# Group norm, local attention, modulated deformable 3x3 convolution, with residuals

A Trainium2 kernel in Tile, and a series of changes to it. Each change is traced through the code, then its result is given.

For each image, `attention` works through eight 512-pixel chunks held in `image` and adds its projection back; `prepare` then normalizes the result, writes it as row-pair entries into a DRAM table and lets `positions` compute sampling indices `idx` and corner weights `wt`. The main loop consumes 288 blocks per image: a Pool indirect DMA fetches two neighbouring entries for 128 pixels, ScalarE and VectorE combine the four corners, and TensorE transposes the sum and multiplies it by `w_conv`. `fronts` cuts the first half into steps, 144 for every image but the last, and a `while` line on `done` interleaves them with the half-slots of the main loop. PE, Activation, DVE and Pool keep the order of the code under `tc.manual_schedule`. Semaphore waits come from tracked tile accesses and from slot release, with ten `"g"` slots for gathers and four `"idx"` and `"wt"` slots.

## The inputs

The reference program's inputs, by name, type and shape:

~~~text
x: float32 [8, 256, 64, 64]
L0_conv_w_qkv: float32 [768, 256]
L0_conv_w_kg: float32 [36, 192]
L0_conv_b_kg: float32 [36]
L0_conv_alpha: float32 []
L0_conv_beta: float32 []
L0_conv_w_proj: float32 [256, 256]
L1_conv_w_off: float32 [27, 256, 3, 3]
L1_conv_b_off: float32 [27]
L1_conv_w: float32 [256, 256, 3, 3]
~~~

## The kernel

This version passes the check below.

~~~python
from contextlib import ExitStack
import numpy as np
import concourse.bass as bass
import concourse.tile as tile
from concourse import mybir
from concourse._compat import with_exitstack
F32 = mybir.dt.float32
I32 = mybir.dt.int32
AF = mybir.ActivationFunctionType
ALU = mybir.AluOpType
AX = mybir.AxisListType
PSUM = bass.MemoryType.PSUM
DRAM = bass.MemoryType.DRAM
P = 128
C = 256
NT = C // P
H = W = 64
L = H * W
WP = W + 2
R = 8
N = R * W
NB = N // P
NC = H // R
KK = 9
HEADS = 4
NOM = 27
ENTRIES = (H + 2) * WP + 1
ES = 2 * C
T = 8
KT = T + 2
NK = KT * KT
TC = W // T
NH = 2
GROUP = 8
EPS = 1e-5
SLOTS = NC * KK
BLOCKS = SLOTS * NB
SUM_AHEAD = 6
SCALE_AHEAD = SUM_AHEAD + 2
GATHERS = 10
LEAD = SUM_AHEAD + GATHERS
STEPS = 2 * SLOTS
STEPS_AHEAD = 12
STEPS_FIRST = 7 + 1
@with_exitstack
def preact_kernel(ctx: ExitStack, tc: tile.TileContext, a: dict, out: bass.AP):
    nc = tc.nc
    x = a["x"]
    B = x.shape[0]
    const = ctx.enter_context(tc.tile_pool(name="const", bufs=1))
    dram = ctx.enter_context(tc.tile_pool(name="dram", bufs=1, space=DRAM))
    image = const.tile([P, NT, L], F32, tag="x", name="x")
    kept = [dram.tile([P, NT, L], F32, tag=f"x1{i}", name=f"x1{i}") for i in range(2)]
    sources = x.rearrange("b (t p) l -> b p t l", p=P)
    def load_chunk(b, c, queue=nc.sync):
        s = slice(c * N, (c + 1) * N)
        queue.dma_start(image[:, :, s], sources[b][:, :, s])
    def const_tile(name, shape, queue=nc.scalar):
        t = const.tile(shape, F32, tag=name, name=name)
        queue.dma_start(t, a[name])
        return t
    for c in (0, 2, 4, 6, 7):
        load_chunk(0, c)
    gp = ctx.enter_context(tc.tile_pool(name="gp", bufs=GATHERS))
    w_qkv = [gp.tile([96, 4, C], F32, tag="g", name=f"w_qkv{i}") for i in range(2)]
    for i in range(2):
        nc.scalar.dma_start(w_qkv[i], a["w_qkv"][:, 4 * i : 4 * i + 4, :])
    w_kgT = gp.tile([96, 8, KK], F32, tag="g", name="w_kgT")
    nc.scalar.dma_start(w_kgT, a["w_kgT"])
    for c in (1, 3, 5):
        load_chunk(0, c, nc.scalar)
    alpha = const_tile("alpha", [P, 1])
    gmat = const_tile("gmat", [P, P])
    bkg = const_tile("bkg", [P, 1])
    w_qkvT = const_tile("w_qkvT", [P, NT, 3 * C])
    ident = const_tile("ident", [P, P])
    near_k = const_tile("near_k", [P, NK])
    spread = const_tile("spread", [P, NK], nc.sync)
    near = const_tile("near", [NK, T * T], nc.sync)
    turn_y = const_tile("turn_y", [P, 3, KK], nc.sync)
    turn_x = const_tile("turn_x", [P, 3, 3], nc.sync)
    beta = const_tile("beta", [P, 1], nc.sync)
    w_projT = const_tile("w_projT", [P, NT, C], nc.sync)
    w_off = const_tile("w_off", [P, NT, KK, 32], nc.sync)
    b_off = const_tile("b_off", [P, 1], nc.sync)
    base = const_tile("base", [P, NC * NB, 2 * KK], nc.sync)
    eps = const.tile([P, 1], F32, tag="eps", name="eps")
    nc.vector.memset(eps, EPS)
    one = const.tile([P, 1], F32, name="one")
    nc.vector.memset(one, 1.0)
    wts2 = []
    for i in range(2):
        t = const.tile([P, NB, HEADS, 32], F32, tag=f"wts{i}", name=f"wts{i}")
        nc.vector.memset(t, 0.0)
        wts2.append(t)
    xns = [const.tile([P, NT, R + 2, WP], F32, tag=f"xn{i}", name=f"xn{i}") for i in range(3)]
    for t in xns:
        nc.gpsimd.memset(t, 0.0)
    kt = const.tile([P, NT, R + 2, WP], F32, tag="k", name="k")
    vt = const.tile([P, NT, TC, KT, KT], F32, tag="v", name="v")
    nc.gpsimd.memset(kt, 0.0)
    nc.gpsimd.memset(vt, 0.0)
    w_effT = const.tile([P, NT, P // 2], F32, tag="w_effT", name="w_effT")
    nc.vector.memset(w_effT, 0.0)
    zero = gp.tile([P, 2 * ES], F32, tag="g", name="zero")
    nc.vector.memset(zero, 0.0)
    tables = []
    for i in range(min(2, B)):
        t = dram.tile([ENTRIES, ES], F32, tag=f"table{i}", name=f"table{i}")
        tables.append(t)
        nc.sync.dma_start(t[:WP], zero[:WP, :ES])
        nc.sync.dma_start(
            t[WP - 1 : WP - 1 + H * WP].rearrange("(r x) e -> r (x e)", x=WP)[:, : 2 * ES],
            zero[:H],
        )
        for o in range(H * WP, ENTRIES, P):
            n = min(P, ENTRIES - o)
            nc.sync.dma_start(t[o : o + n], zero[:n, :ES])
    w_conv = const_tile("w_conv", [P, NT, KK, C], nc.sync)
    p1 = ctx.enter_context(tc.tile_pool(name="p1", bufs=1))
    p2 = ctx.enter_context(tc.tile_pool(name="p2", bufs=2))
    wp = ctx.enter_context(tc.tile_pool(name="wp", bufs=4))
    ps_a = ctx.enter_context(tc.tile_pool(name="ps_a", bufs=4, space=PSUM))
    ps_t = ctx.enter_context(tc.tile_pool(name="ps_t", bufs=2, space=PSUM))
    ps_o = ctx.enter_context(tc.tile_pool(name="ps_o", bufs=NT, space=PSUM))
    def psum_a(name):
        return ps_a.tile([P, 512], F32, tag="a", name=name)
    class Norm:
        def __init__(self, stats, name):
            self.name = name
            self.mv = mv = p1.tile([P, NT, 2], F32, tag="mv", name=f"mv_{name}")
            for ct in range(NT):
                nc.vector.bn_aggr(mv[:, ct, :], stats[:, ct].rearrange("p c s -> p (c s)"))
        def means(self):
            mv, name = self.mv, self.name
            ps = psum_a(f"gn_{name}")
            nc.tensor.matmul(ps[:, 0:NT], gmat, mv[:, :, 0], start=True, stop=True)
            self.gn = gn = p2.tile([P, 3, NT], F32, tag="gn", name=f"gn_{name}")
            nc.vector.tensor_copy(gn[:, 0, :], ps[:, 0:NT])
            self.d = d = p1.tile([P, NT], F32, tag="gnd", name=f"gnd_{name}")
            nc.vector.tensor_sub(d, mv[:, :, 0], gn[:, 0, :])
            nc.vector.tensor_mul(d, d, d)
            nc.vector.tensor_add(d, d, mv[:, :, 1])
        def ready(self):
            gn, name = self.gn, self.name
            ps = psum_a(f"gv_{name}")
            nc.tensor.matmul(ps[:, 0:NT], gmat, self.d, start=True, stop=True)
            std = p1.tile([P, NT], F32, tag="gns", name=f"gns_{name}")
            nc.scalar.activation(std, ps[:, 0:NT], AF.Sqrt, bias=eps)
            nc.vector.reciprocal(gn[:, 1, :], std)
            nc.vector.scalar_tensor_tensor(
                gn[:, 2, :], gn[:, 0, :], -1.0, gn[:, 1, :], ALU.mult, ALU.mult
            )
            return gn
    def folded():
        ps = psum_a("eff")[:, : NT * HEADS * KK].rearrange(
            "p (c h k) -> p c h k", c=NT, h=HEADS
        )
        for ct in range(NT):
            for h in range(HEADS):
                for i in range(2):
                    nc.tensor.matmul(
                        ps[:, ct, h, :],
                        w_qkv[h // 2][:, 2 * (h % 2) + i, ct * P : (ct + 1) * P],
                        w_kgT[:, 2 * h + i, :],
                        start=(i == 0),
                        stop=(i == 1),
                    )
        return ps
    def fold(ps):
        for ct in range(NT):
            nc.vector.tensor_scalar(
                w_effT[:, ct, 0 : HEADS * KK],
                ps[:, ct].rearrange("p h k -> p (h k)"),
                alpha,
                None,
                ALU.mult,
            )
        nc.vector.tensor_scalar(bkg, bkg, alpha, None, ALU.mult)
    def normed(xt, gn, c, at, above=None, cts=range(NT)):
        xn = xns[at]
        lo, hi = max(0, R * c - 1), min(H, R * c + R + 1)
        if above is not None:
            kept = 2 if c + 1 < NC else 1
            lo += kept
            nc.vector.tensor_scalar(
                xn[:, :, 0:kept, 1 : W + 1],
                xns[above][:, :, R : R + kept, 1 : W + 1],
                one,
                None,
                ALU.mult,
            )
        if c == 0 and 0 in cts:
            nc.vector.memset(xn[:, :, 0, :], 0.0)
        if c == NC - 1 and 0 in cts:
            nc.vector.memset(xn[:, :, R + 1, :], 0.0)
        even = lo + (hi - lo) // 2 * 2
        for a, b in [(lo, even)] + [(even, hi)] * (even < hi):
            o = a - (R * c - 1)
            for ct in cts:
                nc.vector.tensor_scalar(
                    xn[:, ct, o : o + b - a, 1 : W + 1],
                    xt[:, ct, a * W : b * W].rearrange("p (r w) -> p r w", w=W),
                    gn[:, 0, ct : ct + 1],
                    gn[:, 1, ct : ct + 1],
                    ALU.subtract,
                    ALU.mult,
                )
        return xn
    def strided(t, step, n, offset, size):
        ap = [list(d) for d in t.ap]
        return bass.AP(
            tensor=t.tensor, offset=t.offset + offset, ap=[ap[0], [step, n], *ap[1:-1], [1, size]]
        )
    def window(t, ct, k):
        dy, dx = divmod(k, 3)
        if ct is None:
            return t[:, :, dy : dy + R, dx : dx + W]
        return t[:, ct, dy : dy + R, dx : dx + W]
    stats0: dict = {}
    norm0: dict = {}
    def first_stats(b, c):
        if c == 0:
            stats0[b] = p2.tile([P, NT, NC, 6], F32, tag="stats0", name=f"stats0_{b}")
        for ct in range(NT):
            nc.vector.bn_stats(
                stats0[b][:, ct, c, :], image[:, ct, c * N : (c + 1) * N]
            )
        if c == NC - 1:
            norm0[b] = Norm(stats0[b], f"0_{b}")
    class Attention:
        G = NB * HEADS
        def __init__(self, b, c, xn, stats):
            self.c, self.u, self.xn, self.stats = c, f"{b}_{c}", xn, stats
            self.xt, self.b = image, b
        def q(self, m):
            if m == 0:
                self.qt = p1.tile([P, NT, N], F32, tag="q", name=f"q_{self.u}")
            ps = psum_a(f"psq_{self.u}_{m}")
            for ct in range(NT):
                nc.tensor.matmul(
                    ps,
                    w_qkvT[:, ct, m * P : (m + 1) * P],
                    window(self.xn, ct, 4),
                    start=(ct == 0),
                    stop=(ct == NT - 1),
                )
            nc.scalar.copy(
                self.qt[:, m].rearrange("p (t y x) -> p y t x", y=T, x=T),
                ps.rearrange("p (y t x) -> p y t x", y=T, x=T),
            )
        def carry_k(self):
            if self.c + 1 < NC:
                nc.scalar.copy(kt[:, :, 0:2, :], kt[:, :, R : R + 2, :])
        def carry_v(self):
            if self.c + 1 < NC:
                nc.scalar.copy(
                    vt[:, :, :, 0:2, :].rearrange("p c t y x -> p (c t) (y x)"),
                    vt[:, :, :, R : R + 2, :].rearrange("p c t y x -> p (c t) (y x)"),
                )
        def keyed(self, which, m, to):
            for lo, hi in [(0, 2)] * (self.c == 0) + [(2, R + 2)]:
                ps = psum_a(f"ps{'qkv'[which]}_{self.u}_{lo}_{m}")
                o = which * C + m * P
                for ct in range(NT):
                    nc.tensor.matmul(
                        ps[:, : (hi - lo) * W],
                        w_qkvT[:, ct, o : o + P],
                        self.xn[:, ct, lo:hi, 1 : W + 1],
                        start=(ct == 0),
                        stop=(ct == NT - 1),
                    )
                to(lo, hi, ps[:, : (hi - lo) * W].rearrange("p (r w) -> p r w", w=W))
        def k(self, m):
            self.keyed(
                1, m, lambda lo, hi, ps: nc.scalar.copy(kt[:, m, lo:hi, 1 : W + 1], ps)
            )
        def v(self, m):
            def to(lo, hi, ps):
                nc.scalar.copy(
                    vt[:, m, 1 : TC - 1, lo:hi, :], strided(ps, T, TC - 2, T - 1, KT)
                )
                nc.scalar.copy(
                    strided(vt[:, m, 0, lo:hi, :], (TC - 1) * NK - 1, 2, 1, KT - 1),
                    strided(ps, W - KT + 1, 2, 0, KT - 1),
                )
            self.keyed(2, m, to)
        def products(self, jj):
            if jj == 0:
                self.qk = p1.tile([P, NB, NT, 2, NK], F32, tag="qk", name=f"qk_{self.u}")
            qk = self.qk
            self.both = both = [psum_a(f"qk_{self.u}_{jj}_{h}") for h in range(2)]
            for ct in range(NT):
                for j in range(2):
                    for t in range(2):
                        o = 2 * (2 * jj + j) + t
                        for h in range(2):
                            r = slice(64 * h, 64 * h + 64)
                            n = (2 * j + ct) * NK
                            nc.tensor.matmul(
                                both[h][64 * t : 64 * t + 64, n : n + NK],
                                self.qt[r, ct, o * T * T : (o + 1) * T * T],
                                kt[r, ct, :, T * o : T * o + KT],
                                start=True,
                                stop=True,
                            )
            o = 4 * (jj + 1) * T * T
            holds[:] = [self.qt[:, NT - 1, o - 1 : o]]
        def masked(self, jj):
            for h in range(2):
                nc.vector.tensor_mul(
                    self.qk[:, 2 * jj : 2 * jj + 2, :, h, :],
                    self.both[h][:, : 4 * NK].rearrange("p (j c k) -> p j c k", j=2, c=NT),
                    near_k.unsqueeze(1).unsqueeze(1).to_broadcast([P, 2, NT, NK]),
                )
        def logits_1(self):
            G = self.G
            qk = self.qk.rearrange("p j c h (y x) -> p (j c h y) x", x=KT)
            by = p1.tile([P, G * KT, 3], F32, tag="tw", name=f"by_{self.u}")
            nc.vector.tensor_reduce(
                by, qk[:, :, 0:9].rearrange("p g (a x) -> p g x a", x=3), AX.X, ALU.add
            )
            nc.vector.tensor_add(by[:, :, 0], by[:, :, 0], qk[:, :, 9])
            self.by = by.rearrange("p (g y) x -> p g (y x)", y=KT)
        def logits_2(self):
            G, by = self.G, self.by
            self.lt = lt = p1.tile([P, G, KK], F32, tag="lt", name=f"lt_{self.u}")
            nc.vector.tensor_reduce(
                lt, by[:, :, 0:27].rearrange("p g (a k) -> p g k a", k=KK), AX.X, ALU.add
            )
            nc.vector.tensor_add(lt[:, :, 0:3], lt[:, :, 0:3], by[:, :, 27:30])
        def generated(self):
            ps = psum_a(f"gen_{self.u}")
            for ct in range(NT):
                nc.tensor.matmul(
                    ps[64 * ct : 64 * ct + 64, :],
                    w_effT[:, ct],
                    window(self.xn, ct, 4),
                    start=True,
                    stop=True,
                )
            self.gs = gs = p1.tile([P, N], F32, tag="gs", name=f"gs_{self.u}")
            nc.scalar.activation(
                gs.rearrange("p (t y x) -> p y t x", y=T, x=T),
                ps.rearrange("p (y t x) -> p y t x", y=T, x=T),
                AF.Identity,
                bias=bkg,
            )
        def turned(self):
            ps = psum_a(f"gt_{self.u}")
            for j in range(NB):
                nc.tensor.transpose(
                    ps[:, j * P : (j + 1) * P], self.gs[:, j * P : (j + 1) * P], ident
                )
            self.gt = ps
        def summed(self):
            ps, n = self.gt, HEADS * KK
            self.kb = kb = p1.tile([P, self.G, KK], F32, tag="kb", name=f"kb_{self.u}")
            nc.vector.tensor_reduce(
                kb.rearrange("p (j h) k -> p j (h k)", j=NB),
                ps.rearrange("p (j c k) -> p j k c", j=NB, c=NT)[:, :, 0:n],
                AX.X,
                ALU.add,
            )
        def softmax_1(self):
            G, u, lt = self.G, self.u, self.lt
            mx = p1.tile([P, G], F32, tag="mx", name=f"mx_{u}")
            nc.vector.tensor_reduce(mx, lt, AX.X, ALU.max)
            nc.vector.tensor_sub(lt, lt, mx.unsqueeze(2).to_broadcast([P, G, KK]))
            nc.scalar.activation(lt, lt, AF.Exp)
        def softmax_2(self):
            G, e = self.G, self.lt
            sm = p1.tile([P, G], F32, tag="sm", name=f"sm_{self.u}")
            nc.vector.tensor_reduce(sm, e, AX.X, ALU.add)
            nc.vector.reciprocal(sm, sm)
            nc.vector.tensor_mul(e, e, sm.unsqueeze(2).to_broadcast([P, G, KK]))
        def twisted(self):
            G, kb, u = self.G, self.kb, self.u
            tw = p1.tile([P, G, 3, KK], F32, tag="tw", name=f"tw_{u}")
            nc.vector.tensor_mul(
                tw,
                kb.unsqueeze(2).to_broadcast([P, G, 3, KK]),
                turn_y.unsqueeze(1).to_broadcast([P, G, 3, KK]),
            )
            nc.vector.tensor_reduce(
                kb.rearrange("p g (a x) -> p g a x", a=3),
                tw.rearrange("p g a (y x) -> p g a x y", y=3),
                AX.X,
                ALU.add,
            )
            tw = p1.tile([P, G * 3, 3, 3], F32, tag="tw", name=f"tx_{u}")
            nc.vector.tensor_mul(
                tw,
                kb.rearrange("p g (a x) -> p (g a) x", a=3)
                .unsqueeze(2)
                .to_broadcast([P, G * 3, 3, 3]),
                turn_x.unsqueeze(1).to_broadcast([P, G * 3, 3, 3]),
            )
            nc.vector.tensor_reduce(
                kb.rearrange("p g (a c) -> p (g a) c", c=3), tw, AX.X, ALU.add
            )
        def softmax_3(self):
            nc.vector.scalar_tensor_tensor(
                wts2[self.c % 2].rearrange("p j h k -> p (j h) k")[:, :, 0:KK],
                self.lt,
                beta,
                self.kb,
                ALU.mult,
                ALU.add,
            )
        def weights(self):
            ps = psum_a(f"w_{self.u}")
            for j in range(NB):
                nc.tensor.transpose(
                    ps[:, j * P : (j + 1) * P],
                    wts2[self.c % 2][:, j].rearrange("p h k -> p (h k)"),
                    ident,
                )
            self.wsb = p1.tile([P, N], F32, tag="gs", name=f"wsb_{self.u}")
            nc.scalar.copy(self.wsb, ps)
        def spread_weights(self):
            self.wk = []
            for h in range(HEADS):
                ps = psum_a(f"wk_{self.u}_{h}")
                nc.tensor.matmul(
                    ps[:NK],
                    spread[32 * h : 32 * h + KK],
                    self.wsb[32 * h : 32 * h + KK],
                    start=True,
                    stop=True,
                )
                wk = p2.tile([NK, N], F32, tag="wk", name=f"wk_{self.u}_{h}", bufs=HEADS)
                nc.vector.tensor_mul(
                    wk.rearrange("p (t n) -> p t n", n=T * T),
                    ps[:NK].rearrange("p (t n) -> p t n", n=T * T),
                    near.unsqueeze(1).to_broadcast([NK, TC, T * T]),
                )
                self.wk.append(wk)
        def keys(self, i):
            self.vk = p1.tile([NK, TC // NH, C], F32, tag="vk", name=f"vk_{self.u}_{i}")
            for j in range(TC // NH // 2):
                ps = psum_a(f"vk_{self.u}_{i}_{j}")
                for t in range(2):
                    o = TC // NH * i + 2 * j + t
                    for ct in range(NT):
                        nc.tensor.transpose(
                            ps[:NK, t * C + ct * P : t * C + (ct + 1) * P],
                            vt[:, ct, o].rearrange("p y x -> p (y x)"),
                            ident,
                        )
                nc.scalar.copy(
                    self.vk[:, 2 * j : 2 * j + 2, :].rearrange("p t c -> p (t c)"), ps[:NK]
                )
        def weighted(self, i):
            n = N // NH
            if i == 0:
                self.acc = p1.tile([P, NT, N], F32, tag="q", name=f"acc_{self.u}")
            av = psum_a(f"av_{self.u}_{i}").rearrange("p (m n) -> p m n", m=NT)
            for g in range(2):
                for t in range(TC // NH):
                    for h in range(2):
                        o = 64 * (2 * g + h)
                        nc.tensor.matmul(
                            av[64 * h : 64 * h + 64, g, t * T * T : (t + 1) * T * T],
                            self.vk[:, t, o : o + 64],
                            self.wk[2 * g + h][:, i * n + t * T * T : i * n + (t + 1) * T * T],
                            start=True,
                            stop=True,
                        )
            nc.scalar.copy(self.acc[:, :, i * n : (i + 1) * n], av)
            holds[:] = [self.vk[:, TC // NH - 1, C - 1 : C]]
        def project(self, m):
            ps = psum_a(f"proj_{self.u}_{m}")
            for ct in range(NT):
                nc.tensor.matmul(
                    ps,
                    w_projT[:, ct, m * P : (m + 1) * P],
                    self.acc[:, ct].rearrange("p (t y x) -> p y t x", y=T, x=T),
                    start=(ct == 0),
                    stop=(ct == NT - 1),
                )
            return ps
        def add(self, m, ps):
            x1 = self.xt[:, m, self.c * N : (self.c + 1) * N]
            nc.vector.tensor_add(x1, ps, x1)
        def second_stats(self):
            for ct in range(NT):
                nc.vector.bn_stats(
                    self.stats[:, ct, self.c, :],
                    self.xt[:, ct, self.c * N : (self.c + 1) * N],
                )
            if self.b + 1 == B:
                return
            s = slice(self.c * N, (self.c + 1) * N)
            nc.sync.dma_start(kept[self.b % 2][:, :, s], self.xt[:, :, s])
    def attention(b):
        xt = image
        first = b == 0
        jobs, due[:] = due[:], []
        gn = norm0[b]
        gn.means()
        for job in jobs[:1]:
            job()
        stats = p2.tile([P, NT, NC, 6], F32, tag="stats", name=f"stats1_{b}")
        yield None
        gn = gn.ready()
        yield None
        xn = normed(xt, gn, 0, 2)
        for job in jobs[1:2]:
            job()
        yield None
        d = added = None
        for c in range(NC):
            if c != 1:
                a_ = Attention(b, c, xn, stats)
                a_.q(0)
                if c == 0:
                    for job in jobs[2:3]:
                        job()
                if added:
                    added.second_stats()
                if c in (2, 4, 5, 6, 7):
                    yield None
                    if c == 2:
                        for job in jobs[4:5]:
                            job()
                a_.q(1)
                yield None if c in (0, 2) else "quiet"
            else:
                a_ = follows
            ahead_of = c + 1 < NC
            at = 2 * (c % 2)
            a_.k(0)
            if ahead_of:
                xn = normed(xt, gn, c + 1, at, cts=(0,))
            yield None if ahead_of else "quiet"
            a_.k(1)
            if ahead_of:
                normed(xt, gn, c + 1, at, cts=(1,))
            yield None if ahead_of else "quiet"
            if d and not first:
                d.keys(0)
            a_.products(0)
            if c == 0:
                for job in jobs[3:4]:
                    job()
            yield None if c == 0 else "quiet"
            a_.generated()
            a_.masked(0)
            yield None
            a_.products(1)
            a_.turned()
            yield "quiet"
            if d:
                d.weighted(0)
            else:
                a_.v(0)
            a_.masked(1)
            a_.summed()
            yield None
            a_.logits_1()
            a_.carry_k()
            if d:
                d.keys(1)
                d.carry_v()
                yield None
                a_.v(0)
                a_.logits_2()
                a_.softmax_1()
                yield None
                d.weighted(1)
                a_.twisted()
            else:
                a_.v(1)
                a_.logits_2()
                yield None
                a_.softmax_1()
                a_.twisted()
                follows = Attention(b, 1, xn, stats)
                follows.q(0)
            yield None
            if d:
                a_.v(1)
            else:
                follows.q(1)
            a_.softmax_2()
            a_.softmax_3()
            yield None
            if d:
                d.add(0, d.project(0))
                yield None
            a_.weights()
            if d:
                d.add(1, d.project(1))
                added = d
            yield None
            a_.spread_weights()
            if first:
                a_.keys(0)
            yield None
            d = a_
        if not first:
            d.keys(0)
        added.second_stats()
        yield None
        d.weighted(0)
        yield "quiet"
        d.keys(1)
        yield "quiet"
        d.weighted(1)
        yield "quiet"
        if not first:
            later[0]()
        yield "quiet"
        d.add(0, d.project(0))
        d.add(1, d.project(1))
        d.second_stats()
        gn = Norm(stats, f"1_{b}")
        yield None
        if not first:
            later[1]()
        yield "quiet"
        gn.means()
        yield None
        gn.ready()
        yield gn.gn
    def prepare(b, gn):
        xt = image
        entries = tables[b % 2][: (H + 2) * WP].rearrange("(r x) e -> r x e", x=WP)
        zs: dict = {}
        def flat(c):
            zs[c] = []
            for ct in range(NT):
                z = p2.tile([P, N], F32, tag="wk", name=f"z_{b}_{c}_{ct}", bufs=HEADS)
                nc.scalar.activation(
                    z.rearrange("p (i h w) -> p h i w", h=2, w=W),
                    xt[:, ct, c * N : (c + 1) * N].rearrange("p (h i w) -> p h i w", h=2, w=W),
                    AF.Identity,
                    scale=gn[:, 1, ct : ct + 1],
                    bias=gn[:, 2, ct : ct + 1],
                )
                zs[c].append(z)
        def to_table(c):
            z = zs.pop(c)
            tag = ("qk", "vk", "q")[c % 3]
            ts = p1.tile([P, R // 2, C], F32, tag=tag, name=f"ts_{b}_{c}")
            for i in range(0, R // 2, 2):
                ps = psum_a(f"ptab_{b}_{c}_{i}").rearrange("p (j e) -> p j e", j=2)
                for j in range(2):
                    for ct in range(NT):
                        nc.tensor.transpose(
                            ps[:, j, ct * P : (ct + 1) * P],
                            z[ct][:, (i + j) * P : (i + j + 1) * P],
                            ident,
                        )
                nc.scalar.copy(ts[:, i : i + 2, :], ps)
            y = R * c
            for h in range(2):
                t = ts[W * h : W * h + W]
                ap = [list(d) for d in t.ap]
                pairs = bass.AP(
                    tensor=t.tensor, offset=t.offset, ap=[ap[0], [C, R // 2 - 1], [1, 2 * C]]
                )
                o = y + 1 + R // 2 * h
                nc.sync.dma_start(
                    entries[o : o + R // 2 - 1, 1 : W + 1].rearrange("r x e -> x r e"), pairs
                )
            for r, e, i in [(y + R // 2, 0, R // 2 - 1), (y, C, 0)]:
                for h in range(2):
                    nc.sync.dma_start(
                        entries[r + R // 2 * h, 1 : W + 1, e : e + C],
                        ts[W * h : W * h + W, i, :],
                    )
        class Offsets:
            def __init__(self, c, xn):
                self.c, self.xn = c, xn
            def part(self, lo, hi):
                if lo == 0:
                    self.ps = psum_a(f"om_{b}_{self.c}")
                for n in range(lo, hi):
                    k, ct = divmod(n, NT)
                    tail = n - (KK * NT - 2)
                    for half in range(1 if tail < 0 else 2):
                        g = n % 4 if tail < 0 else tail + 2 * half
                        cols, ys = slice(0, N), slice(0, R)
                        if tail >= 0:
                            cols = slice(half * N // 2, (half + 1) * N // 2)
                            ys = slice(half * R // 2, (half + 1) * R // 2)
                        nc.tensor.matmul(
                            self.ps[32 * g : 32 * g + 32, cols],
                            w_off[:, ct, k, :],
                            window(self.xn, ct, k)[:, ys],
                            start=(n < 4),
                            stop=(tail >= 0),
                        )
                if hi == KK * NT:
                    self.om = p1.tile([P, N], F32, tag="gs", name=f"om_{b}_{self.c}")
                    nc.scalar.activation(self.om, self.ps, AF.Identity, bias=b_off)
            def first(self):
                self.part(0, 8)
            def rest(self):
                self.part(8, KK * NT)
            def all(self):
                self.part(0, KK * NT)
            def turned(self, at=0):
                c = self.c
                ps = psum_a(f"omt_{b}_{c}")
                for j in range(NB):
                    nc.tensor.transpose(
                        ps[:, j * P : (j + 1) * P], self.om[:, j * P : (j + 1) * P], ident
                    )
                if at == 0:
                    turns[:] = [
                        p2.tile([P, 2 * NB, NOM], F32, tag="omt", name=f"omt_{b}_{c}", bufs=3)
                    ]
                nc.vector.tensor_reduce(
                    turns[0][:, at * NB : (at + 1) * NB],
                    ps.rearrange("p (b g o) -> p b o g", b=NB, g=4)[:, :, 0:NOM],
                    AX.X,
                    ALU.add,
                )
                return turns[0]
            def positions(self):
                positions(self.c, self.turned())
        turns: list = []
        more = b + 1 < B
        def positions(c, omt, many=1):
            u = f"{b}_{c}"
            n = many * NB
            omt = omt[:, 0:n]
            def small(name, *shape, dt=F32):
                t = p1.tile([P, 2 * NB, *shape], dt, tag=name, name=f"{name}_{u}")
                return t[:, 0:n]
            mk = small("mk", KK)
            nc.scalar.activation(mk, omt[:, :, 18:27], AF.Sigmoid)
            pos = small("pos", 2 * KK)
            nc.vector.tensor_add(pos, omt[:, :, 0:18], base[:, c * NB : c * NB + n, :])
            nc.vector.tensor_scalar(pos, pos, -1.0, float(H), ALU.max, ALU.min)
            pi = small("pi", 2 * KK, dt=I32)
            nc.vector.tensor_copy(pi, pos)
            gt = small("gt", 2 * KK)
            nc.vector.tensor_sub(gt, pos, pi)
            fr = small("fr", KK, 2, 2).rearrange("p b k x y -> p (b k) x y")
            pos2 = pos.rearrange("p b (k d) -> p (b k) d", d=2)
            gt2 = gt.rearrange("p b (k d) -> p (b k) d", d=2)
            nc.vector.scalar_tensor_tensor(
                fr[:, :, :, 1], gt2, 0.0, gt2, ALU.is_lt, ALU.add
            )
            fl = small("fl", 2 * KK)
            fl2 = fl.rearrange("p b (k d) -> p (b k) d", d=2)
            nc.vector.tensor_sub(fl2, pos2, fr[:, :, :, 1])
            nc.vector.tensor_scalar(fr[:, :, :, 0], fr[:, :, :, 1], -1.0, 1.0, ALU.mult, ALU.add)
            nc.vector.tensor_mul(
                fr[:, :, 0, :],
                fr[:, :, 0, :],
                mk.rearrange("p b k -> p (b k)").unsqueeze(2).to_broadcast([P, n * KK, 2]),
            )
            idx = wp.tile([P, 2 * NB, KK], I32, tag="idx", name=f"idx_{u}")[:, 0:n]
            wt = wp.tile([P, 2 * NB, KK, 4], F32, tag="wt", name=f"wt_{u}")[:, 0:n]
            for m in range(many):
                found[b, c + m] = tuple(t[:, m * NB : (m + 1) * NB] for t in (idx, wt))
            nc.vector.tensor_mul(
                wt.rearrange("p b k (x y) -> p (b k) x y", y=2),
                fr[:, :, 0, :].unsqueeze(2).to_broadcast([P, n * KK, 2, 2]),
                fr[:, :, 1, :].unsqueeze(3).to_broadcast([P, n * KK, 2, 2]),
            )
            fi = small("fi", KK).rearrange("p b k -> p (b k)")
            nc.vector.tensor_scalar(
                fi, fl2[:, :, 0], float(WP * ES), float((WP + 1) * ES), ALU.mult, ALU.add
            )
            nc.vector.scalar_tensor_tensor(
                idx.rearrange("p b k -> p (b k)"),
                fl2[:, :, 1],
                float(ES),
                fi,
                ALU.mult,
                ALU.add,
            )
        xn = normed(xt, gn, 0, 0)
        flat(0)
        yield
        if b > 0:
            later[2]()
        yield
        def next_normed(c):
            xn = normed(xt, gn, c, c % 3, (c - 1) % 3)
            if c > NC - 4:
                flat(c)
            if more and c == 1:
                load_chunk(b + 1, 0)
            if more:
                load_chunk(b + 1, c)
            return xn
        o, pairs = None, {}
        def turn(o):
            pairs[o.c // 2] = o.turned(o.c % 2)
        xn = {0: xn}
        def normed_at(c, part):
            for n in {
                (NC - 4, 0): [NC - 3],
                (NC - 4, 1): [NC - 2],
                (NC - 3, 0): [NC - 1],
            }.get((c, part), [c + 1] if part and c < NC - 4 else []):
                xn[n] = next_normed(n)
        for c in range(NC - 2):
            to_table(c)
            if o:
                turn(o)
            if c == 2:
                positions(0, pairs[0], 2)
            if c <= NC - 4:
                flat(c + 1)
            normed_at(c, 0)
            yield
            o = Offsets(c, xn[c])
            o.all()
            if more and c > 0:
                first_stats(b + 1, c - 1)
            normed_at(c, 1)
            yield
        to_table(NC - 2)
        six = Offsets(NC - 2, xn[NC - 2])
        if more:
            first_stats(b + 1, NC - 3)
        yield
        to_table(NC - 1)
        turn(o)
        if more:
            first_stats(b + 1, NC - 2)
        yield
        six.part(0, 6)
        if more:
            first_stats(b + 1, NC - 1)
        yield
        six.part(6, 12)
        o = Offsets(NC - 1, xn[NC - 1])
        if not more:
            yield
            six.part(12, KK * NT)
            positions(2, pairs[1], 2)
            yield
            turn(six)
            yield
            for n in range(0, KK * NT, 6):
                o.part(n, n + 6)
                if n == 6:
                    positions(4, pairs[2], 2)
                yield
            turn(o)
            for n in range(8):
                yield
            positions(6, pairs[3], 2)
            yield
            return
        later[:] = [o.first, o.rest, o.positions]
        due[:] = [
            lambda: six.part(12, KK * NT),
            lambda: turn(six),
            lambda: positions(2, pairs[1], 2),
            lambda: positions(4, pairs[2], 2),
            lambda: positions(6, pairs[3]),
        ]
        yield "quiet"
    found: dict = {}
    later: list = []
    due: list = []
    def fronts():
        for b in range(B):
            gn = None
            for got in attention(b):
                gn = got
                yield got == "quiet"
            for got in prepare(b, gn):
                yield got == "quiet"
    state: dict = {}
    rows: dict = {}
    sums: dict = {}
    holds: list = []
    marks = const.tile([P, 2], F32, name="marks")
    held, rest = (marks[:, i : i + 1] for i in range(2))
    pause = const.tile([P, 160], F32, name="pause")
    def gather(i):
        if i >= B * BLOCKS:
            return
        b, n = divmod(i, BLOCKS)
        c, k, j = n // NB // KK, n // NB % KK, n % NB
        g = gp.tile([P, 4 * C], F32, tag="g", name=f"g_{i}")
        nc.gpsimd.indirect_dma_start(
            out=g,
            out_offset=None,
            in_=tables[b % 2],
            in_offset=bass.IndirectOffsetOnAxis(ap=found[b, c][0][:, j, k : k + 1], axis=1),
        )
        rows[i] = g
    def scale(i):
        if i >= B * BLOCKS:
            return
        b, n = divmod(i, BLOCKS)
        c, k, j = n // NB // KK, n // NB % KK, n % NB
        s = gp.tile([P, C], F32, tag="s", name=f"s_{i}", bufs=NB + SUM_AHEAD)
        g, w = rows.pop(i), found[b, c][1][:, j, k]
        nc.scalar.activation(s, g[:, 0:C], AF.Copy, scale=w[:, 0:1])
        sums[i] = s, g, w
    def sum_corners(i):
        work = [sums[n] for n in (i, i + 1) if n in sums]
        for q in range(1, 4):
            for s, g, w in work:
                nc.vector.scalar_tensor_tensor(
                    s, g[:, q * C : (q + 1) * C], w[:, q : q + 1], s, ALU.mult, ALU.add
                )
    def ahead(i):
        scale(i + SCALE_AHEAD)
        scale(i + SCALE_AHEAD + 1)
        if state.pop("quiet", False) or i >= (B - 1) * BLOCKS:
            nc.vector.memset(rest, 0.0)
        sum_corners(i + SUM_AHEAD)
    def gathers(i):
        if holds:
            nc.gpsimd.memset(holds.pop(), 0.0)
        last = i + LEAD >= (B - 1) * BLOCKS
        if i >= (B - 1) * BLOCKS and i % NB == 0:
            nc.gpsimd.tensor_copy(held, state["v", i // NB % SLOTS][:, NT - 1, N - 1 : N])
        for n in range(2):
            gather(i + LEAD + n)
            if last:
                nc.gpsimd.memset(pause, 0.0)
    def transposes(b, n):
        c, k = divmod(n, KK)
        u = f"{b}_{c}_{k}"
        pt = [ps_t.tile([P, NB, P], F32, tag="t", name=f"pt_{u}_{ct}") for ct in range(NT)]
        for j in range(NB):
            s = sums.pop(b * BLOCKS + NB * n + j)[0]
            for ct in range(NT):
                nc.tensor.transpose(pt[ct][:, j, :], s[:, ct * P : (ct + 1) * P], ident)
        v = p2.tile([P, NT, N], F32, tag="vt", name=f"vt_{u}")
        for ct in range(NT):
            nc.scalar.copy(v[:, ct, :], pt[ct].rearrange("p b n -> p (b n)"))
        state["v", n] = v
    def product(b, n, m):
        c, k = divmod(n, KK)
        if k == KK // 2 and m == 0:
            if b + 1 < B:
                r = p1.tile([P, NT, N], F32, tag="r", name=f"r_{b}_{c}")
                nc.sync.dma_start(r, kept[b % 2][:, :, c * N : (c + 1) * N])
                state["r"] = r
        if k == 0:
            state["po"] = state.get("po", [None] * NT)[:]
            if b + 1 == B and c % 2:
                state["po"][m] = psum_a(f"po_{b}_{c}_{m}")
            else:
                state["po"][m] = ps_o.tile([P, 512], F32, tag="o", name=f"po_{b}_{c}_{m}")
        po, v = state["po"], state["v", n]
        if m == NT - 1:
            del state["v", n]
        for ct in range(NT):
            nc.tensor.matmul(
                po[m],
                w_conv[:, ct, k, m * P : (m + 1) * P],
                v[:, ct, :],
                start=(k == 0 and ct == 0),
                stop=(b + 1 < B and k == KK - 1 and ct == NT - 1),
            )
        if b + 1 == B and k == KK - 1:
            x1 = image[:, m, c * N : (c + 1) * N]
            nc.tensor.matmul(po[m], ident, x1, start=False, stop=True)
    def finished(b, c, m):
        if m == 0:
            state["y"] = p1.tile([P, NT, N], F32, tag="y", name=f"y_{b}_{c}")
        nc.scalar.copy(state["y"][:, m], state["po"][m])
    def stored(b, c, m=slice(0, NT)):
        r = state["y"][:, m]
        if b + 1 < B:
            r, y = state["r"][:, m], r
            nc.vector.tensor_add(r, y, r)
        nc.sync.dma_start(
            out[b].rearrange("(t p) l -> p t l", p=P)[:, m, c * N : (c + 1) * N], r
        )
    ordered = {
        mybir.EngineType.PE,
        mybir.EngineType.Activation,
        mybir.EngineType.DVE,
        mybir.EngineType.Pool,
    }
    with tc.manual_schedule(engines=ordered):
        ps = folded()
        for c in (0, 2, 1, 4, 3, 6, 5, 7):
            first_stats(0, c)
        fold(ps)
        steps = fronts()
        for n in range(STEPS):
            next(steps, None)
        for n in range(STEPS_FIRST - 4):
            next(steps, None)
        for i in range(GATHERS):
            gather(i)
        for i in range(0, SUM_AHEAD, 2):
            if i == 0:
                scale(0)
                scale(1)
            scale(i + 2)
            scale(i + 3)
            sum_corners(i)
            gather(i + GATHERS)
            gather(i + GATHERS + 1)
            for n in range(2 if i == 0 else 1):
                next(steps, None)
        done = STEPS + STEPS_FIRST
        last = None
        for n in range(B * SLOTS + 1):
            late, last = last, None
            if n > 0 and n % KK == 0:
                last = divmod(n // KK - 1, NC)
            for m in range(NT):
                if n < B * SLOTS:
                    if m == 0:
                        transposes(*divmod(n, SLOTS))
                    if not last:
                        ahead(NB * n + 2 * m)
                if late and m == 0:
                    stored(*late)
                if n > 0:
                    product(*divmod(n - 1, SLOTS), m)
                if last:
                    finished(*last, m)
                    ahead(NB * n + 2 * m)
                    if n == B * SLOTS:
                        stored(*last, slice(m, m + 1))
                h = NT * n + m + 1
                goal = h * STEPS + min(h, STEPS) * (STEPS_AHEAD - STEPS_FIRST)
                while (done - STEPS - STEPS_FIRST) * STEPS < goal:
                    state["quiet"] = next(steps, True)
                    done += 1
                if n < B * SLOTS:
                    gathers(NB * n + 2 * m)
def _constants():
    p = np.arange(P)
    k = np.arange(KK)
    f = np.float32
    gmat = (p[:, None] // GROUP == p[None] // GROUP).astype(f) / f(GROUP)
    key, at = np.arange(NK), np.arange(T * T)
    ky, kx = key // KT, key % KT
    dy, dx = ky[:, None] - at // T, kx[:, None] - at % T
    near = ((dy >= 0) & (dy <= 2) & (dx >= 0) & (dx <= 2)).astype(f)
    spread = np.zeros((P, NK), f)
    for g in range(HEADS):
        spread[32 * g + ky % 3 * 3 + kx % 3, key] = 1
    a, i = np.arange(3)[:, None], np.arange(3)
    turns = ((i + np.arange(3)[:, None, None] - a) % 3 == 0).astype(f)
    turn_y = np.repeat(turns[p % (T * T) // T % 3], 3, axis=2)
    turn_x = turns[p % T % 3]
    base = np.zeros((P, NC * NB, KK, 2), f)
    base[..., 0] = (2 * np.arange(NC * NB)[None, :, None] + p[:, None, None] // W) + k // 3 - 1
    base[..., 1] = (p[:, None, None] % W) + k % 3 - 1
    return {
        "gmat": gmat,
        "spread": spread,
        "near": near,
        "near_k": np.concatenate([near.T, near.T]),
        "turn_y": turn_y,
        "turn_x": turn_x,
        "base": base.reshape(P, NC * NB, 2 * KK),
        "ident": np.eye(P, dtype=f),
    }
def _laid_out(x, w_qkv, w_kg, b_kg, alpha, beta, w_proj, w_off, b_off, w):
    off = np.zeros((P, NT, KK, 32), np.float32)
    off[..., :NOM] = w_off.reshape(NOM, NT, P, KK).transpose(2, 1, 3, 0)
    boff = np.zeros((P, 1), np.float32)
    boff[:NOM, 0] = b_off
    bkg = np.zeros((P, 1), np.float32)
    bkg[: HEADS * KK, 0] = b_kg.reshape(HEADS * KK)
    return {
        "x": x.reshape(x.shape[0], C, L),
        "w_qkvT": w_qkv.reshape(3 * C, NT, P).transpose(2, 1, 0),
        "w_qkv": w_qkv.reshape(8, 96, C).transpose(1, 0, 2),
        "w_kgT": w_kg.reshape(HEADS, KK, 2, 96).transpose(3, 0, 2, 1).reshape(96, 8, KK),
        "bkg": bkg,
        "alpha": np.broadcast_to(alpha.reshape(1, 1), (P, 1)),
        "beta": np.broadcast_to(beta.reshape(1, 1), (P, 1)),
        "w_projT": w_proj.reshape(C, NT, P).transpose(2, 1, 0),
        "w_off": off,
        "b_off": boff,
        "w_conv": w.reshape(C, NT, P, KK).transpose(2, 1, 3, 0),
    }
def kernel(**inputs):
    import concourse.bacc as _bacc
    from concourse.bass_utils import run_bass_kernel_spmd as _run
    v = {n.split("_conv_")[-1]: np.asarray(t) for n, t in inputs.items()}
    arrays = {f"in_{n}_dram": np.ascontiguousarray(t) for n, t in {**_laid_out(**v), **_constants()}.items()}
    nc = _bacc.Bacc("TRN2", target_bir_lowering=False, num_devices=1)
    args = {
        n[3:-5]: nc.dram_tensor(n, t.shape, mybir.dt.from_np(t.dtype), kind="ExternalInput").ap()
        for n, t in arrays.items()
    }
    b = v["x"].shape[0]
    out = nc.dram_tensor("out_0_dram", (b, C, L), F32, kind="ExternalOutput").ap()
    with tile.TileContext(nc) as tc:
        preact_kernel(tc, args, out)
    r = _run(nc, [arrays], core_ids=[0])
    return r.results[0]["out_0_dram"].reshape(b, C, H, W)
~~~

## The check

Each version is built for the chip and then run in the instruction-level simulator with its race detector on. The run must end, and the outputs must be finite and agree with the reference within bounds. A version can fail by a data race (a PSUM bank conflict among them), a semaphore race, a deadlock, NaN or inf, wrong values, a read of memory that it has not written, or a refusal by the build. The simulator fills memory that was never written with NaN and refuses most reads of bytes that still belong to an earlier tile. Tile gives a tile its slot at its first write; tiles of one tag take their slots in the order in which the code first writes them, while other ready work may be reordered; a deadlock over slots is found when the kernel is built.

## Change 1, to the kernel above

~~~diff
--- before.py
+++ after.py
@@ -102,20 +102,16 @@
     nc.gpsimd.memset(vt, 0.0)
     w_effT = const.tile([P, NT, P // 2], F32, tag="w_effT", name="w_effT")
     nc.vector.memset(w_effT, 0.0)
-    zero = gp.tile([P, 2 * ES], F32, tag="g", name="zero")
+    zero = gp.tile([P, 4 * C], F32, tag="g", name="zero")[:, :ES]
     nc.vector.memset(zero, 0.0)
     tables = []
     for i in range(min(2, B)):
         t = dram.tile([ENTRIES, ES], F32, tag=f"table{i}", name=f"table{i}")
         tables.append(t)
-        nc.sync.dma_start(t[:WP], zero[:WP, :ES])
-        nc.sync.dma_start(
-            t[WP - 1 : WP - 1 + H * WP].rearrange("(r x) e -> r (x e)", x=WP)[:, : 2 * ES],
-            zero[:H],
-        )
+        nc.sync.dma_start(t[:WP], zero[:WP])
         for o in range(H * WP, ENTRIES, P):
             n = min(P, ENTRIES - o)
-            nc.sync.dma_start(t[o : o + n], zero[:n, :ES])
+            nc.sync.dma_start(t[o : o + n], zero[:n])
     w_conv = const_tile("w_conv", [P, NT, KK, C], nc.sync)
     p1 = ctx.enter_context(tc.tile_pool(name="p1", bufs=1))
     p2 = ctx.enter_context(tc.tile_pool(name="p2", bufs=2))
@@ -495,7 +491,7 @@
             nc.sync.dma_start(kept[self.b % 2][:, :, s], self.xt[:, :, s])
     def attention(b):
         xt = image
-        first = b == 0
+        first, only = b == 0, b + 1 == B
         jobs, due[:] = due[:], []
         gn = norm0[b]
         gn.means()
@@ -519,7 +515,7 @@
                         job()
                 if added:
                     added.second_stats()
-                if c in (2, 4, 5, 6, 7):
+                if c in (2, 4, 5, 6, 7) or only and c > 2:
                     yield None
                     if c == 2:
                         for job in jobs[4:5]:
@@ -590,6 +586,8 @@
                 d.add(0, d.project(0))
                 yield None
             a_.weights()
+            if only and c == 2:
+                yield "quiet"
             if d:
                 d.add(1, d.project(1))
                 added = d
@@ -723,7 +721,6 @@
             def positions(self):
                 positions(self.c, self.turned())
         turns: list = []
-        more = b + 1 < B
         def positions(c, omt, many=1):
             u = f"{b}_{c}"
             n = many * NB
@@ -782,14 +779,44 @@
         if b > 0:
             later[2]()
         yield
+        if b + 1 == B:
+            to_table(0)
+            flat(1)
+            yield
+            o = Offsets(0, xn)
+            o.all()
+            flat(2)
+            yield
+            for c in range(1, NC):
+                to_table(c)
+                if c == 1:
+                    o.positions()
+                if c + 2 < NC:
+                    flat(c + 2)
+                if 1 < c < 6:
+                    yield
+                yield
+            done = taken[b]
+            for c, h in zip(range(1, NC), (1, 8, 13, 43, 48, 79, 84)):
+                while done < STEPS + STEPS_AHEAD + h:
+                    yield
+                    done += 1
+                o = Offsets(c, normed(xt, gn, c, c % 3))
+                yield
+                o.first()
+                yield
+                o.rest()
+                yield
+                o.positions()
+                yield
+                done += 4
+            return
         def next_normed(c):
             xn = normed(xt, gn, c, c % 3, (c - 1) % 3)
-            if c > NC - 4:
-                flat(c)
-            if more and c == 1:
+            flat(c)
+            if c == 1:
                 load_chunk(b + 1, 0)
-            if more:
-                load_chunk(b + 1, c)
+            load_chunk(b + 1, c)
             return xn
         o, pairs = None, {}
         def turn(o):
@@ -808,50 +835,27 @@
                 turn(o)
             if c == 2:
                 positions(0, pairs[0], 2)
-            if c <= NC - 4:
-                flat(c + 1)
             normed_at(c, 0)
             yield
             o = Offsets(c, xn[c])
             o.all()
-            if more and c > 0:
+            if c > 0:
                 first_stats(b + 1, c - 1)
             normed_at(c, 1)
             yield
         to_table(NC - 2)
         six = Offsets(NC - 2, xn[NC - 2])
-        if more:
-            first_stats(b + 1, NC - 3)
+        first_stats(b + 1, NC - 3)
         yield
         to_table(NC - 1)
         turn(o)
-        if more:
-            first_stats(b + 1, NC - 2)
+        first_stats(b + 1, NC - 2)
         yield
         six.part(0, 6)
-        if more:
-            first_stats(b + 1, NC - 1)
+        first_stats(b + 1, NC - 1)
         yield
         six.part(6, 12)
         o = Offsets(NC - 1, xn[NC - 1])
-        if not more:
-            yield
-            six.part(12, KK * NT)
-            positions(2, pairs[1], 2)
-            yield
-            turn(six)
-            yield
-            for n in range(0, KK * NT, 6):
-                o.part(n, n + 6)
-                if n == 6:
-                    positions(4, pairs[2], 2)
-                yield
-            turn(o)
-            for n in range(8):
-                yield
-            positions(6, pairs[3], 2)
-            yield
-            return
         later[:] = [o.first, o.rest, o.positions]
         due[:] = [
             lambda: six.part(12, KK * NT),
@@ -864,13 +868,17 @@
     found: dict = {}
     later: list = []
     due: list = []
+    taken: dict = {}
     def fronts():
         for b in range(B):
             gn = None
+            taken[b] = 0
             for got in attention(b):
                 gn = got
+                taken[b] += 1
                 yield got == "quiet"
             for got in prepare(b, gn):
+                taken[b] += 1
                 yield got == "quiet"
     state: dict = {}
     rows: dict = {}
@@ -917,8 +925,8 @@
     def gathers(i):
         if holds:
             nc.gpsimd.memset(holds.pop(), 0.0)
-        last = i + LEAD >= (B - 1) * BLOCKS
-        if i >= (B - 1) * BLOCKS and i % NB == 0:
+        last = i >= (B - 1) * BLOCKS
+        if last and i % NB == 0:
             nc.gpsimd.tensor_copy(held, state["v", i // NB % SLOTS][:, NT - 1, N - 1 : N])
         for n in range(2):
             gather(i + LEAD + n)
~~~

The change drops the `zero` DMA over `t[WP - 1 : WP - 1 + H * WP]`, calls `flat(c)` from `next_normed`, and gives the last image its own `prepare` schedule driven by `taken`. Two things are to be checked: whether every entry of `tables` that a `gather` reads, columns 0 and `WP - 1` included, has been written, and whether `found[b, c]` is set before the first `gather` of each chunk.

`to_table` writes only `1 : W + 1`, columns 1 to 64 of the 66-entry rows 0 to 64. The zero DMAs that stay are `t[:WP]`, row 0, and the loop from `H * WP` = 4224 to `ENTRIES` = 4357, rows 64 and 65 plus one spare entry. The dropped DMA wrote two adjacent entries from index 65 in steps of 66: column 65 of rows 0 to 63 and column 0 of rows 1 to 64. So columns 0 and 65 of rows 1 to 63, 126 entries per table, have no writer.

`positions(0, pairs[0], 2)` runs in step 133 of image 0, and the first `gather` follows 148 steps. The last image sets its chunks in steps 133 to 244, each ahead of the gather at step 149 + 18c. `found` is in time.

A left-edge pixel at taps 0, 3 and 6 has x base -1, and `pos` is clamped at -1.0, so any x offset below 1 floors to -1 and `idx` names column 0. For floor rows 0 to 62 that entry is NaN fill in `tables[0]`. The gather reads it, and even a zero weight would keep it NaN.

Verdict: it produces NaN or inf.

Result: the version produced NaN or inf.

~~~text
NonfiniteError: table0_132 has 1024 nan elements, 0.78125% of the runs that the gather moves
~~~

## Change 2, to the kernel above

~~~diff
--- before.py
+++ after.py
@@ -876,8 +876,7 @@
     rows: dict = {}
     sums: dict = {}
     holds: list = []
-    marks = const.tile([P, 2], F32, name="marks")
-    held, rest = (marks[:, i : i + 1] for i in range(2))
+    rest = const.tile([P, 1], F32, name="rest")
     pause = const.tile([P, 160], F32, name="pause")
     def gather(i):
         if i >= B * BLOCKS:
@@ -918,8 +917,6 @@
         if holds:
             nc.gpsimd.memset(holds.pop(), 0.0)
         last = i + LEAD >= (B - 1) * BLOCKS
-        if i >= (B - 1) * BLOCKS and i % NB == 0:
-            nc.gpsimd.tensor_copy(held, state["v", i // NB % SLOTS][:, NT - 1, N - 1 : N])
         for n in range(2):
             gather(i + LEAD + n)
             if last:
~~~

The change removes the Pool copy from `state["v", ...]` into `held` during the last image and replaces `marks` by a one-column `rest` tile. Two things are to be checked: whether each `gather` into a reused `"g"` slot still waits for the `scale` and `sum_corners` that read it, and whether each `gather` still follows the writes of its table by `to_table` and its indices by `positions`.

Tag `"g"` has `bufs=GATHERS`, ten slots. In half-slot h, `gathers` runs with i = 2(h - 1) and fills blocks 2h + 14 and 2h + 15, which take over from blocks 2h + 4 and 2h + 5. `sum_corners(i + SUM_AHEAD)` reads exactly those two, and `ahead` calls it earlier in the same pass; their `scale` ran one pass before. The removed copy read a column of `v` and wrote `held`, never a `"g"` tile. The gather's wait comes from release by those readers and stands.

The copy ran only in the last image. Every earlier image takes 126 + 18 = 144 steps, so from h = 109 on the last image has done h + 156 - 144(B - 1) steps, and chunk c's first gather comes at step 149 + 18c: 149, 185, 221 and 257 for c = 0, 2, 4, 6. `to_table(NC - 1)` runs in step 142, and the `positions` calls for those pairs run in steps 133, 145, 148 and 158. `tables[b % 2]` and the `idx` tile are operands of the gather itself, so both waits remain.

Verdict: it passes the check.

Result: the version passed the check.

## Change 3, to the kernel above

This one passes the check and is taken as given; a later change starts from it.

~~~diff
--- before.py
+++ after.py
@@ -864,13 +864,17 @@
     found: dict = {}
     later: list = []
     due: list = []
+    taken: dict = {}
     def fronts():
         for b in range(B):
             gn = None
+            taken[b] = 0
             for got in attention(b):
                 gn = got
+                taken[b] += 1
                 yield got == "quiet"
             for got in prepare(b, gn):
+                taken[b] += 1
                 yield got == "quiet"
     state: dict = {}
     rows: dict = {}
@@ -917,8 +921,8 @@
     def gathers(i):
         if holds:
             nc.gpsimd.memset(holds.pop(), 0.0)
-        last = i + LEAD >= (B - 1) * BLOCKS
-        if i >= (B - 1) * BLOCKS and i % NB == 0:
+        last = i >= (B - 1) * BLOCKS
+        if last and i % NB == 0:
             nc.gpsimd.tensor_copy(held, state["v", i // NB % SLOTS][:, NT - 1, N - 1 : N])
         for n in range(2):
             gather(i + LEAD + n)
~~~

## Change 4, on top of change 3

~~~diff
--- before.py
+++ after.py
@@ -26,6 +26,8 @@
 NOM = 27
 ENTRIES = (H + 2) * WP + 1
 ES = 2 * C
+TJ = 6
+TP = R * WP // TJ
 T = 8
 KT = T + 2
 NK = KT * KT
@@ -495,7 +497,7 @@
             nc.sync.dma_start(kept[self.b % 2][:, :, s], self.xt[:, :, s])
     def attention(b):
         xt = image
-        first = b == 0
+        first, only = b == 0, b + 1 == B
         jobs, due[:] = due[:], []
         gn = norm0[b]
         gn.means()
@@ -519,7 +521,7 @@
                         job()
                 if added:
                     added.second_stats()
-                if c in (2, 4, 5, 6, 7):
+                if c in (2, 4, 5, 6, 7) or only and c > 2:
                     yield None
                     if c == 2:
                         for job in jobs[4:5]:
@@ -590,6 +592,8 @@
                 d.add(0, d.project(0))
                 yield None
             a_.weights()
+            if only and c == 2:
+                yield "quiet"
             if d:
                 d.add(1, d.project(1))
                 added = d
@@ -723,7 +727,6 @@
             def positions(self):
                 positions(self.c, self.turned())
         turns: list = []
-        more = b + 1 < B
         def positions(c, omt, many=1):
             u = f"{b}_{c}"
             n = many * NB
@@ -782,14 +785,45 @@
         if b > 0:
             later[2]()
         yield
+        if b + 1 == B:
+            to_table(0)
+            flat(1)
+            yield
+            o = Offsets(0, xn)
+            o.all()
+            flat(2)
+            yield
+            for c in range(1, NC):
+                to_table(c)
+                if c == 1:
+                    o.positions()
+                if c + 2 < NC:
+                    flat(c + 2)
+                if 1 < c < 6:
+                    yield
+                yield
+            done = taken[b]
+            for c, h in zip(range(1, NC), (1, 8, 13, 43, 48, 79, 84)):
+                while done < STEPS + STEPS_AHEAD + h:
+                    yield
+                    done += 1
+                o = Offsets(c, normed(xt, gn, c, c % 3))
+                yield
+                o.first()
+                yield
+                o.rest()
+                yield
+                o.positions()
+                yield
+                done += 4
+            return
         def next_normed(c):
             xn = normed(xt, gn, c, c % 3, (c - 1) % 3)
             if c > NC - 4:
                 flat(c)
-            if more and c == 1:
+            if c == 1:
                 load_chunk(b + 1, 0)
-            if more:
-                load_chunk(b + 1, c)
+            load_chunk(b + 1, c)
             return xn
         o, pairs = None, {}
         def turn(o):
@@ -814,44 +848,23 @@
             yield
             o = Offsets(c, xn[c])
             o.all()
-            if more and c > 0:
+            if c > 0:
                 first_stats(b + 1, c - 1)
             normed_at(c, 1)
             yield
         to_table(NC - 2)
         six = Offsets(NC - 2, xn[NC - 2])
-        if more:
-            first_stats(b + 1, NC - 3)
+        first_stats(b + 1, NC - 3)
         yield
         to_table(NC - 1)
         turn(o)
-        if more:
-            first_stats(b + 1, NC - 2)
+        first_stats(b + 1, NC - 2)
         yield
         six.part(0, 6)
-        if more:
-            first_stats(b + 1, NC - 1)
+        first_stats(b + 1, NC - 1)
         yield
         six.part(6, 12)
         o = Offsets(NC - 1, xn[NC - 1])
-        if not more:
-            yield
-            six.part(12, KK * NT)
-            positions(2, pairs[1], 2)
-            yield
-            turn(six)
-            yield
-            for n in range(0, KK * NT, 6):
-                o.part(n, n + 6)
-                if n == 6:
-                    positions(4, pairs[2], 2)
-                yield
-            turn(o)
-            for n in range(8):
-                yield
-            positions(6, pairs[3], 2)
-            yield
-            return
         later[:] = [o.first, o.rest, o.positions]
         due[:] = [
             lambda: six.part(12, KK * NT),
~~~

The change gives the last image its own branch in `prepare`, writing all table chunks first and spacing later `Offsets` by `taken`, and adds two yields to its `attention`. Two things are to be checked: whether every `to_table` write and `found[b, c]` precedes, in the code's order, the gathers needing it, and whether each `positions` call reuses `idx` and `wt` slots whose readers come earlier.

The last image's `attention` yields 128 times: 126, one more at c = 3 and one at c = 2. `later[2]()` then runs in step 130, ahead of the previous image's chunk 7 gather at step 131. The new branch calls `to_table(0)` in step 131 and `to_table(7)` in step 143, and chunk 0's `positions` in step 133. `taken[b]` is then 143; each later chunk waits for 156 + h and calls `positions` in step 160 + h: 161, 168, 173, 203, 208, 239, 244. Chunk c's first gather comes at step 149 + 18c: 149, 167, 185, 203, 221, 239, 257, 275. Every table write and `found` entry is earlier in the code.

`"idx"` and `"wt"` have four slots. The eight tiles of the last image follow tiles for chunks 2-3, 4-5, 6 and 7 of the image before. The last readers of `"wt"`, the `sum_corners` of the tile four places back, precede steps 81, 117, 135, 153, 171, 189, 207 and 225. The writes come in steps 133, 161, 168, 173, 203, 208, 239 and 244, so each write comes later in the code than the readers of its slot; the gathers that read `"idx"` come five half-slots before those `sum_corners`.

Verdict: it passes the check.

Result: the version passed the check.

## Change 5, on top of change 4

~~~diff
--- before.py
+++ after.py
@@ -819,8 +819,7 @@
             return
         def next_normed(c):
             xn = normed(xt, gn, c, c % 3, (c - 1) % 3)
-            if c > NC - 4:
-                flat(c)
+            flat(c)
             if c == 1:
                 load_chunk(b + 1, 0)
             load_chunk(b + 1, c)
@@ -842,8 +841,6 @@
                 turn(o)
             if c == 2:
                 positions(0, pairs[0], 2)
-            if c <= NC - 4:
-                flat(c + 1)
             normed_at(c, 0)
             yield
             o = Offsets(c, xn[c])
~~~

The change makes `next_normed` call `flat(c)` for every chunk and removes the separate `flat(c + 1)` call from the chunk loop of `prepare`. Two things are to be checked: whether `zs[c]` is filled before each `to_table(c)` pops it, within the four `"wk"` slots, and whether `flat(c)` reads its chunk of `image` before `load_chunk(b + 1, c)` overwrites it.

`normed_at` calls `next_normed` for chunks 1 to 4 at the end of passes 0 to 3, for 5 and 6 in the two halves of pass 4, and for 7 in the first half of pass 5. `to_table(c)` opens pass c, and `to_table(6)` and `to_table(7)` follow the loop, so each `zs[c]` is filled before its pop. A chunk takes two `"wk"` slots of four. `flat(c)` therefore reuses the slots of chunk c - 2, and `to_table(c - 2)` has opened an earlier pass or the same one: `flat(6)` follows `to_table(4)`, and `flat(7)` follows `to_table(5)`. The version it starts from ran `flat(5)` twice, and that repeat is gone.

Inside `next_normed` the order is `normed`, `flat(c)`, then `load_chunk(b + 1, c)`, so the DMA that overwrites chunk c is traced after ScalarE's read of it and waits. Chunk 0 is reloaded at c = 1, after `flat(0)` ran before the loop. No later `normed` needs old rows either: chunk c + 1 starts at row 8c + 9 (8c + 8 for the last), past chunk c's final row 8c + 7.

Verdict: it passes the check.

Result: the version passed the check.

## Change 6, to the kernel above

~~~diff
--- before.py
+++ after.py
@@ -654,23 +654,27 @@
                             ident,
                         )
                 nc.scalar.copy(ts[:, i : i + 2, :], ps)
-            y = R * c
+            half = R // 2
             for h in range(2):
                 t = ts[W * h : W * h + W]
-                ap = [list(d) for d in t.ap]
-                pairs = bass.AP(
-                    tensor=t.tensor, offset=t.offset, ap=[ap[0], [C, R // 2 - 1], [1, 2 * C]]
-                )
-                o = y + 1 + R // 2 * h
+                y = R * c + half * h
+                p = list(t.ap[0])
+                pairs = bass.AP(tensor=t.tensor, offset=t.offset, ap=[p, [C, half - 1], [1, 2 * C]])
+                ends = bass.AP(
+                    tensor=t.tensor, offset=t.offset, ap=[p, [(half - 1) * C, 2], [1, C]]
+                )
+                e = entries[y : y + half, 1 : W + 1].rearrange("r x e -> x r e")
                 nc.sync.dma_start(
-                    entries[o : o + R // 2 - 1, 1 : W + 1].rearrange("r x e -> x r e"), pairs
-                )
-            for r, e, i in [(y + R // 2, 0, R // 2 - 1), (y, C, 0)]:
-                for h in range(2):
-                    nc.sync.dma_start(
-                        entries[r + R // 2 * h, 1 : W + 1, e : e + C],
-                        ts[W * h : W * h + W, i, :],
-                    )
+                    entries[y + 1 : y + half, 1 : W + 1].rearrange("r x e -> x r e"), pairs
+                )
+                nc.sync.dma_start(
+                    bass.AP(
+                        tensor=e.tensor,
+                        offset=e.offset + C,
+                        ap=[list(e.ap[0]), [half * WP * ES - C, 2], [1, C]],
+                    ),
+                    ends,
+                )
         class Offsets:
             def __init__(self, c, xn):
                 self.c, self.xn = c, xn
~~~

The change merges the four single-row DMAs at the end of `to_table` into one two-row DMA per half, with hand-built source `ends` and a hand-built destination over `e.tensor`. Two things are to be checked: whether offset `e.offset + C` and step `half * WP * ES - C` reach exactly the two half-entries previously written, and whether gathers from `tables` are ordered after writes through that destination.

`entries` has strides `WP * ES` = 33792 per row and 512 per column. `e` starts at row y = 8c + 4h, column 1, and after the rearrange `e.ap[0]` is [512, 64]. Adding `C` = 256 lands on the second half of row y. One step of 4 · 33792 - 256 = 134912 lands on the first half of row y + 4. `ends` steps `(half - 1) * C` = 768 inside a 1024-element row of `ts`, so it supplies i = 0 and then i = 3. The four old DMAs sent i = 0 to row y at offset `C` and i = 3 to row y + 4 at offset 0, the same places. The furthest row is 64, inside the 66, and the `pairs` rows y + 1 to y + 3 are unchanged.

The destination is built on `e.tensor`, the tensor of `tables[b % 2]`, which `gather` passes as `in_`. The kernel already writes through such a pattern: `strided` over `vt` is an output in `v` and is read by `keys`. `to_table(NC - 1)` runs in step 142 of its image, and that image's gathers start after step 148, so each gather waits for these DMAs to complete.

Verdict: it passes the check.

Result: the version passed the check.
